# A change to a kernel

A Trainium2 kernel in raw Bass. Each change is traced through the code before it is run; then its result is given, and at the end why.

## The inputs

From the reference program:

~~~python
kernel_name = 'mk_gnn_ffn_d1_gnn_r8_d13a0a'
~~~

The reference program's inputs, by name, type and shape:

~~~text
x: float32 [6250, 256]
src: int32 [206250]
dst: int32 [206250]
edge_type_8: int32 [206250]
node_type_5: int32 [6250]
L0_gnn_basis0: float32 [4, 256, 256]
L0_gnn_comp0: float32 [8, 4]
L0_gnn_root0: float32 [256, 256]
L0_gnn_bias0: float32 [256]
L0_gnn_basis1: float32 [4, 256, 256]
L0_gnn_comp1: float32 [8, 4]
L0_gnn_root1: float32 [256, 256]
L0_gnn_bias1: float32 [256]
L0_gnn_lin_w: float32 [5, 256, 256]
L0_gnn_lin_b: float32 [5, 256]
L0_ffn_gamma: float32 [256]
L0_ffn_beta: float32 [256]
L0_ffn_Wr: float32 [256, 8]
L0_ffn_br: float32 [8]
L0_ffn_W1: float32 [8, 256, 512]
L0_ffn_b1: float32 [8, 512]
L0_ffn_W2: float32 [8, 512, 256]
L0_ffn_b2: float32 [8, 256]
~~~

## The kernel

This version passes the check below. Parts that the changes do not touch are left out, as marked.

~~~python
from contextlib import ExitStack
import itertools
import concourse.bass as bass
from concourse import mybir
ALU = mybir.AluOpType
ACT = mybir.ActivationFunctionType
AX = mybir.AxisListType
F32 = mybir.dt.float32
BF16 = mybir.dt.bfloat16
I32 = mybir.dt.int32
U32 = mybir.dt.uint32
P = 128
N, D, E, R, NBASIS, TYPES = 6250, 256, 206250, 8, 4, 5
EXPERTS, HID = 8, 512
EPS = 1e-5
HALVES = D // P
HCH = HID // P
BD = 64
SLOTS = BD * R
BLOCKS = -(-N // BD)
PAIRS = -(-N // P)
NPAD = PAIRS * P
LAST = N - (PAIRS - 1) * P
MEAN = E / N
START = 1
RUN = 3
BEHIND = 4
TILES = 18
CAP = TILES * P
EROWS, ECOLS = 110, E // 110
EWINDOWS = E // CAP + 2
PADLEN, PADROWS = EWINDOWS * CAP - E, 6
PADKEY = float(BLOCKS * SLOTS)
GROUP = 7
GROUPS = PAIRS // GROUP
PARTS = 3
MROWS = (BLOCKS + 1) * SLOTS
SPARE = BLOCKS * SLOTS + P
MIXES = R * NBASIS
STEPS = -(-E // P)
QUADS = SLOTS // P
MCOLS = D + 1
SPAN = 8
COLS = SPAN * R
TOP = SLOTS - COLS
FIELDS, FIELD = 4, 6
WORDS = (TILES - 2) // FIELDS
class Chain:
    def __init__(self, eng, sem):
        self.eng, self.sem, self.base, self.n = eng, sem, 0, 0
    def begin(self, base):
        self.base, self.n = base, 0
    def link(self, ins):
        self.n += 1
        ins.then_inc(self.sem, 1)
        self.eng.wait_ge(self.sem, self.base + self.n)
def build(nc, x, src, dst, etype, ntype, basis0, comp0, root0, bias0, basis1, comp1, root1, bias1,
          lin_w, lin_b, gamma, beta, Wr, br, W1, b1, W2, b2, out):
    with ExitStack() as ctx:
        def sb(name, shape, dt):
            return ctx.enter_context(nc.sbuf_tensor(name, shape, dt))
        def sem(name):
            return ctx.enter_context(nc.semaphore(name))
        def dram(name, shape, dt):
            return nc.dram_tensor(name, shape, dt, kind="Internal").ap()
# ... lines 66 to 99 left out
        ones_f = sb("ones_f", [P, P], F32)
        iota_b = sb("iota_b", [P, COLS], BF16)
        iota8 = sb("iota8", [P, EXPERTS], F32)
        pid = sb("pid", [P, 1], F32)
        hot = sb("hot", [P, 2, TILES, COLS], BF16)
        idx = sb("idx", [P, 2, TILES], I32)
        rel = sb("rel", [P, 2, TILES], F32)
        off = sb("off", [1, 2, WORDS], I32)
        inv = sb("inv", [P, 2, SLOTS], F32)
# ... lines 109 to 130 left out
        def carve(t, at, n):
            return t[:, at:at + n]
        GW = GROUP * D
# ... lines 134 to 165 left out
        before = x1[:, P:P + BLOCKS]
# ... lines 167 to 171 left out
        MW = QUADS * MCOLS
# ... lines 173 to 175 left out
        g_sum = carve(early, 3 * MW + 384, MCOLS)
        same = carve(early, 3 * MW + 648, P // 2).bitcast(BF16)
        below = carve(early, 3 * MW + 712, P)
        before_me = carve(early, 3 * MW + 840, P)
        g_key = carve(early, 3 * MW + 968, 1)
        g_srcf = carve(early, 3 * MW + 969, 1)
        g_src = carve(early, 3 * MW + 970, 1).bitcast(I32)
        g_dest = carve(early, 3 * MW + 971, 1).bitcast(I32)
        g_tmp = carve(early, 3 * MW + 972, 3)
        spare_row = carve(early, 3 * MW + 975, 1)
        in_window = carve(early, 2 * CAP, BLOCKS * TILES).rearrange("p (b t) -> p b t", t=TILES)
        general_i = sb("general_i", [1, 1], I32)
        last_tile = sb("last_tile", [1, BLOCKS], I32)
        last_count = sb("last_count", [1, 2, BLOCKS], I32)
        bank = [ctx.enter_context(nc.psum_tensor(f"bank{i}", [P, 512], F32)) for i in range(8)]
        S = bank[0:2]
        T, T2, C = bank[2], bank[3], bank[4]
        HP = bank[4:6]
        YP = bank[6:8]
        ROOTED = bank[5]
        LG = T2[:, 384:384 + EXPERTS]
        raw_in = [sem(f"raw_in{i}") for i in range(3)]
        s_const = sem("s_const")
        weights_in = sem("weights_in")
        basis_in = [sem(f"basis_in{i}") for i in range(2)]
        ffn_in = sem("ffn_in")
        edges_f = sem("edges_f")
        keys_out = sem("keys_out")
        srcs_out = sem("srcs_out")
        s_before = sem("s_before")
        s_count = sem("s_count")
        row_ready = sem("row_ready")
        rows_in = sem("rows_in")
        start_ready = sem("start_ready")
        win_in = sem("win_in")
        win_rel = sem("win_rel")
        win_T = sem("win_T")
        rel_copied = sem("rel_copied")
        idx_copied = sem("idx_copied")
        tables_ready = sem("tables_ready")
        same_ready = sem("same_ready")
        s_general = sem("s_general")
        tables_out = sem("tables_out")
        pool_waited = sem("pool_waited")
        sp_waited = sem("sp_waited")
        s_dve = sem("s_dve")
        mixed_ready = sem("mixed_ready")
        xg_in = [sem(f"xg_in{i}") for i in range(2)]
        g_stat = sem("g_stat")
        g_norm = sem("g_norm")
        g_var = sem("g_var")
        g_std = sem("g_std")
        ln_var = sem("ln_var")
        ln_std = sem("ln_std")
        margin_done = sem("margin_done")
        tanh_done = sem("tanh_done")
        g_hi = sem("g_hi")
        g_rest = sem("g_rest")
        g_mid = sem("g_mid")
        g_lo = sem("g_lo")
        g_T = sem("g_T")
        g_Tc = sem("g_Tc")
        g_out = [sem(f"g_out{i}") for i in range(2)]
        idx_in = [sem(f"idx_in{i}") for i in range(2)]
        gathered = [sem(f"gathered{k}") for k in range(TILES)]
        used = {k: sem(f"used{k}") for k in range(RUN - 1, TILES, RUN)}
        hot_ready = sem("hot_ready")
        sc_ready = sem("sc_ready")
        tr_done = sem("tr_done")
        relu_done = sem("relu_done")
        hT_done = sem("hT_done")
        feat_saved = sem("feat_saved")
        root_ps = sem("root_ps")
        root_added = sem("root_added")
        hi_done = sem("hi_done")
        rest_done = sem("rest_done")
        mid_done = sem("mid_done")
        lo_done = sem("lo_done")
        parts_out = sem("parts_out")
        inv_out = sem("inv_out")
        inv_in = [sem(f"inv_in{i}") for i in range(2)]
        node_in = sem("node_in")
        mask_done = sem("mask_done")
        bias_node_in = sem("bias_node_in")
        bias_mask_done = sem("bias_mask_done")
        bias_ps = sem("bias_ps")
        bias_added = sem("bias_added")
        bias_out = sem("bias_out")
# ... lines 264 to 281 left out
        N_WEIGHTS = 13
# ... lines 283 to 299 left out
        def summed(eng, G, h, back=0):
            eng.wait_ge(used[TILES - 1], G * 2 + (START + h + 1 - back))
        def is_general(eng):
            eng.wait_ge(general_known, 1)
            return eng.value_load(general_i[0:1, 0:1], min_val=0, max_val=1)
# ... lines 305 to 310 left out
        def _(sp):
# ... lines 312 to 316 left out
            def load_group(i, g):
                if g >= 2:
                    sp.wait_ge(g_norm, g - 1)
                if g == GROUPS - 1:
                    base = g * GROUP * P
                    sp.dma_start(xg[i][:, 0:GROUP - 1, :], x[base:base + (GROUP - 1) * P, :].rearrange(
                        "(t p) d -> p t d", p=P)).then_inc(xg_in[i], 16)
                    sp.dma_start(xg[i][0:LAST, GROUP - 1, :], x[N - LAST:N, :]).then_inc(xg_in[i], 16)
                else:
                    sp.dma_start(xg[i], x_g[g]).then_inc(xg_in[i], 16)
            def store_group(i, g):
                sp.wait_ge(g_hi, g + 1)
                sp.wait_ge(g_mid, g + 1)
                sp.wait_ge(g_lo, g + 1)
                sp.dma_start(tab_g[g], gparts[i].rearrange("p t q d -> p t (q d)")).then_inc(g_out[i], 16)
# ... lines 332 to 369 left out
            general = is_general(sp)
            def plain():
                sp.sem_inc(sp_waited, 1)
            def load_edges(h, G, p):
                summed(sp, G, h, back=2)
                plain()
                b = p * 2 + h
                with sp.If(general):
                    sp.dma_start(sums_sb[h], sums_d[bass.ds(b * SLOTS, SLOTS), :].rearrange(
                        "(q p) c -> p q c", p=P)).then_inc(sums_in[h], 16)
                with sp.Else():
                    load_tables(h, b)
            def general_sums(layer):
                sp.wait_ge(zeros_made, layer + 1)
                with sp.Fori(layer * (BLOCKS + 1), (layer + 1) * (BLOCKS + 1)) as b:
# ... lines 385 to 387 left out
                    sp.wait_ge(sums_cleared, b * 16 + 16)
                    plain()
                with sp.Fori(0, STEPS) as i:
                    for v, a in ((g_key, key_d), (g_srcf, src_d)):
                        sp.dma_start(v, a[bass.ds(i * P, P)].rearrange("(p a) -> p a", a=1)).then_inc(edge_in, 16)
                    sp.wait_ge(added, i * 16 + (layer * STEPS * 16 + 16))
                    plain()
            def load_tables(h, b):
                cut = bass.ds(b, 1)
                sp.dma_start(idx[:, h, :], idx_d[:, cut, :].rearrange("p a t -> p (a t)")).then_inc(idx_in[h], 16)
                sp.dma_start(rel[:, h, :], rel_d[:, cut, :].rearrange("p a t -> p (a t)")).then_inc(idx_in[h], 16)
                sp.dma_start(off[0:1, h, :], off_d[cut, :]).then_inc(idx_in[h], 16)
            def store_inv(p):
                sp.wait_ge(sc_ready, p * 2 + (START + 2))
                sp.dma_start(inv_p[bass.ds(p, 1), :, :], inv[0:1, :, :]).then_inc(inv_out, 16)
# ... lines 403 to 413 left out
            def load_expert(e):
                at = bass.ds(e, 1)
                sp.dma_start(w1_sb[:, at, :, :].rearrange("p e k h -> p (e k) h"),
                             W1[at, :, :].rearrange("e (k p) h -> p (e k) h", p=P)).then_inc(ffn_in, 16)
                sp.dma_start(w2_sb[:, at, :, :].rearrange("p e c d -> p (e c) d"),
                             W2[at, :, :].rearrange("e (c p) d -> p (e c) d", p=P)).then_inc(ffn_in, 16)
            def load_bias_nodes(p, n=P):
                sp.wait_ge(bias_out, 16 * (p + START))
                at = bass.ds(p * P, n)
                sp.dma_start(zn[0:n, :], x[at, :]).then_inc(bias_node_in, 16)
                sp.dma_start(ntrow[:, 0:n], ntype[at].partition_broadcast(TYPES)).then_inc(bias_node_in, 16)
            def first_layer(p):
                for h in range(2):
                    load_edges(h, p, p)
                store_inv(p - 1)
                load_bias_nodes(p - 1)
# ... lines 430 to 442 left out
            def load_inv(h, G, p):
                sp.wait_ge(sc_ready, G * 2 + (START + h - 1))
                sp.dma_start(inv[:, h, :], inv_p[bass.ds(p, 1), h, :].rearrange(
                    "a s -> (a s)").partition_broadcast(P)).then_inc(inv_in[h], 16)
            def load_nodes(p, n=P):
                sp.wait_ge(lin_acc, START + TYPES * p)
                at = bass.ds(p * P, n)
                sp.dma_start(xcur[0:n, :], typed_x_d[at, :]).then_inc(node_in, 16)
                sp.dma_start(ntcol[0:n, :], ntype[at].rearrange("(p a) -> p a", a=1)).then_inc(node_in, 16)
# ... lines 452 to 457 left out
            def store_out(r, n=P):
                sp.wait_ge(y_acc, 2 * START + (r + 1) * EXPERTS)
                sp.dma_start(out[bass.ds(r * P, n), :], o[0:n, :]).then_inc(out_done, 16)
            def second_layer(p, r=None):
                for h in range(2):
                    load_edges(h, p + PAIRS, p)
                    load_inv(h, p + PAIRS, p)
                    if h == 0 and r is not None:
                        store_out(r)
                load_nodes(p - 1)
# ... lines 468 to 473 left out
            for r in range(PAIRS - BEHIND + 1, PAIRS):
                store_out(r, LAST if r == PAIRS - 1 else P)
            sp.wait_ge(out_done, 16 * (START + PAIRS))
        @block.gpsimd
        def _(gp):
            def plain():
                gp.sem_inc(pool_waited, 1)
            gp.memset(padt[0], PADKEY)
# ... lines 482 to 487 left out
            gp.iota(limit_row[:, :], [[SLOTS, BLOCKS]], base=0, channel_multiplier=0,
                    allow_small_or_imprecise_dtypes=True)
            gp.iota(iota_b[:, :], [[1, COLS]], base=0, channel_multiplier=0,
                    allow_small_or_imprecise_dtypes=True)
            gp.iota(iota8[:, :], [[1, EXPERTS]], base=0, channel_multiplier=0,
# ... lines 493 to 514 left out
            def gather(layer, h, k):
                gp.indirect_dma_start(out=slot[:, k, :], out_offset=None, in_=table[layer],
                                      in_offset=bass.IndirectOffsetOnAxis(ap=idx[:, h, k:k + 1], axis=0)).then_inc(gathered[k], 16)
# ... lines 518 to 567 left out
        def _(act_):
            sc = nc.scalar
            def group_deviation(g):
                act_.wait_ge(g_var, g + 1)
                sc.activation(gvar[:, :], gvar[:, :], ACT.Sqrt, bias=eps_col[:, :]).then_inc(g_std, 1)
            def norm_group(i, g):
                act_.wait_ge(g_stat, g + 1)
                if g >= 2:
                    act_.wait_ge(g_Tc, g - 1)
                    act_.wait_ge(g_rest, g - 1)
                for t in range(GROUP):
                    last = sc.activation(xn[i][:, t, :], xg[i][:, t, :], ACT.Identity,
                                         bias=gshift[:, i, t:t + 1], scale=grstd[:, i, t:t + 1])
                last.then_inc(g_norm, 1)
            def group_hi(i, g):
                act_.wait_ge(g_norm, g + 1)
                if g >= 2:
                    act_.wait_ge(g_out[i], 8 * (g - i))
                sc.activation(gparts[i][:, :, 0, :], xn[i], ACT.Copy).then_inc(g_hi, 1)
            def group_mid(i, g):
                act_.wait_ge(g_rest, g + 1)
                sc.activation(gparts[i][:, :, 1, :], grest, ACT.Copy).then_inc(g_mid, 1)
            def turned_group(g):
                for j in range(4):
                    n = min(4, 2 * GROUP - 4 * j) // 2
                    act_.wait_ge(g_T, g * 4 + j + 1)
                    node = g * (GROUP * P) + j * 2 * P
                    for k in range(HALVES):
                        last = sc.activation(featT[:, k, node:node + n * P],
                                             bank[j][:, k * n * P:(k + 1) * n * P], ACT.Copy)
                last.then_inc(g_Tc, 1)
# ... lines 599 to 638 left out
            def relu(layer, G, p):
                if layer == 0:
                    act_.wait_ge(tr_done, G + 1)
                    act_.wait_ge(hT_done, p)
                    act_.wait_ge(feat_saved, START + p)
                else:
                    act_.wait_ge(root_added, p + 1)
                for k in range(HALVES):
                    summed_up = T[:, k * P:(k + 1) * P] if layer == 0 else hcur[:, k, :]
                    last = sc.activation(hcur[:, k, :], summed_up, ACT.Relu,
                                         bias=bias_sb[layer][:, k:k + 1])
                last.then_inc(relu_done, 1)
            def publish(p):
                act_.wait_ge(hT_done, p + 1)
                act_.wait_ge(parts_out, p * 16)
                sc.activation(parts[:, 0, :], T2[:, 0:D], ACT.Copy).then_inc(hi_done, 1)
                act_.wait_ge(rest_done, START + p + 1)
                sc.activation(parts[:, 1, :], rest[:, :], ACT.Copy).then_inc(mid_done, 1)
                act_.wait_ge(lo_done, START + p + 1)
                act_.wait_ge(mid_done, START + p + 1)
                act_.dma_start(tab_p[bass.ds(p, 1), :, :].rearrange("a p d -> (a p) d"),
                               parts[:, :, :].rearrange("p q d -> p (q d)")).then_inc(parts_out, 16)
                act_.wait_ge(bias_added, START + p + 1)
                act_.dma_start(typed_x_d[bass.ds(p * P, P), :], zn[:, :]).then_inc(bias_out, 16)
# ... lines 663 to 667 left out
            def gelu(r, e):
                act_.wait_ge(h_ps, r * EXPERTS + e + 1)
                if e >= 2:
                    act_.wait_ge(y_ps, r * EXPERTS + e - 1)
                for c in range(HCH):
                    last = sc.activation(act[:, e % 2, c, :], HP[e % 2][:, c * P:(c + 1) * P], ACT.Gelu,
                                         bias=b1_sb[:, e * HCH + c:e * HCH + c + 1])
                last.then_inc(h_act, 1)
            def deviation(q, i):
                act_.wait_ge(ln_var, q * 2 + i + 1)
                sc.activation(std[:, :], mv[:, 1:2], ACT.Sqrt, bias=eps_col[:, :]).then_inc(ln_std, 1)
# ... lines 679 to 718 left out
        def _(dve):
            v = nc.vector
            ch = Chain(dve, s_dve)
            chg = Chain(dve, s_general)
            def plain(at=0):
                v.memset(idle[:, at:at + 1], 0.0)
            dve.wait_ge(s_const, 3)
            B = slice(0, BLOCKS)
            def group_stats(i, g):
                dve.wait_ge(xg_in[i], 8 * (g - i) + 16 + (16 if g == GROUPS - 1 else 0))
                if g >= 2:
                    dve.wait_ge(g_norm, g - 1)
                plain()
                for t in range(GROUP):
                    last = v.bn_stats(gstats[:, t, :], xg[i][:, t, :])
                ch.link(last)
                plain()
                for t in range(GROUP):
                    last = v.bn_aggr(gmv[:, t, :], gstats[:, t, :])
                ch.link(last)
                v.tensor_copy(gvar[:, :], gmv[:, :, 1]).then_inc(g_var, 1)
            def group_scale(i, g):
                dve.wait_ge(g_std, g + 1)
                ch.link(v.reciprocal(grstd[:, i, :], gvar[:, :]))
                v.scalar_tensor_tensor(out=gshift[:, i, :], in0=gmv[:, :, 0], scalar=-1.0,
                                       in1=grstd[:, i, :], op0=ALU.mult, op1=ALU.mult).then_inc(g_stat, 1)
            def group_rest(i, g):
                dve.wait_ge(g_hi, g + 1)
                if g >= 1:
                    dve.wait_ge(g_mid, g)
                    dve.wait_ge(g_lo, g)
                v.tensor_tensor(grest, xn[i], gparts[i][:, :, 0, :], ALU.subtract).then_inc(g_rest, 1)
                dve.wait_ge(g_rest, g + 1)
            def group_mid(i, g):
                v.tensor_copy(gparts[i][:, :, 1, :], grest).then_inc(g_mid, 1)
            def group_lo(i, g):
                dve.wait_ge(g_mid, g + 1)
                v.tensor_tensor(gparts[i][:, :, 2, :], grest, gparts[i][:, :, 1, :],
                                ALU.subtract).then_inc(g_lo, 1)
# ... lines 758 to 770 left out
            def find_starts():
                dve.wait_ge(rows_in, 16)
                ch.link(v.tensor_scalar(rows, rows, limit_col[B, 0:1], None, ALU.is_lt))
                ch.link(v.tensor_reduce(found[B, 1:2], rows, AX.X, ALU.add))
                ch.link(v.scalar_tensor_tensor(out=found[B, 2:3], in0=found[B, 0:1], scalar=float(ECOLS),
                                               in1=found[B, 1:2], op0=ALU.mult, op1=ALU.add))
                v.tensor_copy(start_i[B, :], found[B, 2:3]).then_inc(start_ready, 1)
            def make_tables():
# ... lines 779 to 782 left out
                ch.link(v.tensor_scalar(low_i, first_i, R - 1, None, ALU.bitwise_and))
                v.memset(step, float(COLS))
                ch.link(v.tensor_tensor(bound, first_i, low_i, ALU.subtract))
                ch.link(v.tensor_scalar(bound, bound, float(TOP), None, ALU.min))
# ... lines 787 to 794 left out
                v.tensor_scalar(short[B, :], base[:, TILES - 1:TILES], float(TOP), None, ALU.is_lt)
                v.tensor_tensor(keys, keys, base.unsqueeze(2).broadcast_to([BLOCKS, TILES, P]),
                                ALU.subtract).then_inc(win_rel, 1)
                for j in range(TILES // 2):
# ... lines 799 to 803 left out
            def check_tables():
                ch.link(v.tensor_scalar(in_window, rel_all, 0.0, None, ALU.is_ge))
                ch.link(v.scalar_tensor_tensor(out=in_window, in0=rel_all, scalar=float(COLS), in1=in_window,
                                               op0=ALU.is_lt, op1=ALU.mult))
                v.tensor_copy(in_last[:, :], in_window[:, :, TILES - 1])
# ... lines 809 to 872 left out
                                           op0=ALU.mult, op1=ALU.add).then_inc(dest_ready, 1)
                    dve.wait_ge(edge_sum, n + 1)
                    v.tensor_copy(g_sum, T2[:, 0:MCOLS]).then_inc(edge_sum_out, 1)
                    assert chg.n == 3
            def mix_bases(layer, G, first=0, last_=MIXES, at=0):
                if first == 0:
                    if not isinstance(G, int) or G > 0:
                        dve.wait_ge(tr_done, G)
                    dve.wait_ge(sc_ready, G * 2 + (START + 2))
                for j in range(first, last_):
                    r, b = divmod(j, NBASIS)
                    s = comp_sb[layer][:, r * NBASIS + b:r * NBASIS + b + 1]
                    if r == 0:
                        ins = v.tensor_scalar(mixed[:, b, :, :], scaled[:, at, :, r, :], s, None, ALU.mult)
                    else:
                        ins = v.scalar_tensor_tensor(out=mixed[:, b, :, :], in0=scaled[:, at, :, r, :],
                                                     scalar=s, in1=mixed[:, b, :, :], op0=ALU.mult, op1=ALU.add)
                    if b == NBASIS - 1 and r < R - 1:
                        ch.link(ins)
                if last_ == MIXES:
                    ins.then_inc(mixed_ready, 1)
            def one_hots(layer, h, G):
                with dve.If(general):
                    pass
                with dve.Else():
                    dve.wait_ge(idx_in[h], G * 48 + 48)
                    summed(dve, G, h, back=2)
                    if layer == 0:
                        for k in range(TILES):
                            last = v.tensor_scalar(hot[:, h, k, :], iota_b[:, :], rel[:, h, k:k + 1], None,
                                                   ALU.is_equal)
                    else:
                        last = v.tensor_tensor(hot[:, h, :, :],
                                               iota_b[:, :].unsqueeze(1).broadcast_to([P, TILES, COLS]),
                                               rel[:, h, :].unsqueeze(2).broadcast_to([P, TILES, COLS]),
                                               ALU.is_equal)
                    last.then_inc(hot_ready, 1)
            def scale(layer, h, G, p, at=0):
                summed(dve, G, h)
                iv = inv[:, h, :]
                if layer == 0:
                    dve.wait_ge(inv_out, p * 16)
                    ch.link(v.tensor_scalar(iv, C[:, :], 1.0, None, ALU.max))
                    ch.link(v.reciprocal(iv, iv))
                else:
                    dve.wait_ge(inv_in[h], p * 16 + 16)
                if h == 0:
                    dve.wait_ge(mixed_ready, G if layer == 0 or isinstance(p, int) and p == 0 else G - 1)
                for k in range(HALVES):
                    last = v.tensor_tensor(
                        scaled[:, at, k, :, h * BD:(h + 1) * BD].rearrange("p r n -> p n r"),
                        S[k][:, :].rearrange("p (n r) -> p n r", r=R),
                        iv.rearrange("p (n r) -> p n r", r=R), ALU.mult)
                last.then_inc(sc_ready, 1)
            def save(p):
                dve.wait_ge(root_ps, p + 1)
                v.tensor_copy(featT[:, :, bass.ds(p * P, P)],
                              ROOTED[:, 0:D].rearrange("p (k n) -> p k n", k=HALVES)).then_inc(feat_saved, 1)
                dve.wait_ge(hi_done, p + 1)
                dve.wait_ge(mid_done, START + p)
                dve.wait_ge(lo_done, START + p)
                v.tensor_tensor(rest[:, :], T2[:, 0:D], parts[:, 0, :], ALU.subtract).then_inc(rest_done, 1)
                dve.wait_ge(mid_done, START + p + 1)
                v.tensor_tensor(parts[:, 2, :], rest[:, :], parts[:, 1, :], ALU.subtract).then_inc(lo_done, 1)
                dve.wait_ge(bias_ps, p + 1)
                v.tensor_tensor(zn[:, :], YP[0][:, 0:D], zn[:, :], ALU.add).then_inc(bias_added, 1)
            def bias_mask(p):
                dve.wait_ge(bias_node_in, p * 32 + 32)
                v.tensor_scalar(tmaskT[0:TYPES, :], ntrow[:, :], pid[0:TYPES, 0:1], None,
                                ALU.is_equal).then_inc(bias_mask_done, 1)
            def layer_norm(dst_, src_, count):
                plain()
                ch.link(v.bn_stats(stats[:, :], src_))
                plain()
                v.bn_aggr(mv[:, :], stats[:, :]).then_inc(ln_var, 1)
                dve.wait_ge(ln_std, count)
                ch.link(v.reciprocal(rstd[:, :], std[:, :]))
                return v.tensor_scalar(dst_, src_, mv[:, 0:1], rstd[:, 0:1], ALU.subtract, ALU.mult)
            def add_root(p):
                dve.wait_ge(tr_done, p + (PAIRS + 1))
                v.tensor_tensor(hcur[:, :, :], T[:, 0:D].rearrange("p (k n) -> p k n", k=HALVES),
                                featT[:, :, bass.ds(p * P, P)], ALU.add).then_inc(root_added, 1)
            def masks(p):
                dve.wait_ge(node_in, p * 32 + 32)
                v.tensor_scalar(tmask[:, :], iota8[:, 0:TYPES], ntcol[:, 0:1], None,
                                ALU.is_equal).then_inc(mask_done, 1)
                dve.wait_ge(mask_done, p + 1)
            def typed(q):
                for j in range(TYPES):
                    dve.wait_ge(lin_ps, q * TYPES + j + 1)
                    acc = xcur if j == 0 else x1
                    v.scalar_tensor_tensor(out=x1[:, :], in0=YP[j % 2][:, 0:D], scalar=tmask[:, j:j + 1],
                                           in1=acc[:, :], op0=ALU.mult, op1=ALU.add).then_inc(lin_acc, 1)
                    dve.wait_ge(lin_acc, START + q * TYPES + j + 1)
                dve.wait_ge(znT_done, START + q)
                ch.link(layer_norm(zn[:, :], x1[:, :], q * 2 + 1))
                layer_norm(zn[:, :], zn[:, :], q * 2 + 2).then_inc(zn_done, 1)
            def margin(p):
                dve.wait_ge(lg_done, p + 1)
                v.tensor_tensor(lg[:, :], LG, br_sb[:, :], ALU.add).then_inc(lg_read, 1)
                dve.wait_ge(lg_read, p + 1)
                plain()
                ch.link(v.max(top[:, :], lg[:, :]))
                plain()
                ch.link(v.max_index(topi[:, :], top[:, :], lg[:, :]))
                v.tensor_copy(topf[:, :], topi[:, 0:2])
                v.tensor_tensor(soft[:, 0:1], top[:, 0:1], top[:, 1:2], ALU.subtract).then_inc(margin_done, 1)
            def route(p):
                dve.wait_ge(tanh_done, p + 1)
                v.tensor_scalar(soft[:, 2:3], soft[:, 1:2], 0.5, 0.5, ALU.mult, ALU.add)
                ch.link(v.tensor_scalar(soft[:, 3:4], soft[:, 1:2], -0.5, 0.5, ALU.mult, ALU.add))
                v.tensor_scalar(wfull[:, 2, :], iota8[:, :], topf[:, 0:1], soft[:, 2:3], ALU.is_equal, ALU.mult)
                ch.link(v.tensor_scalar(wfull[:, 1, :], iota8[:, :], topf[:, 1:2], soft[:, 3:4],
                                        ALU.is_equal, ALU.mult))
            def take_weights(p):
                v.tensor_tensor(wfull[:, 0, :], wfull[:, 2, :], wfull[:, 1, :], ALU.add).then_inc(wf_done, 1)
                dve.wait_ge(wf_done, p + 1)
            def expert(r, e):
                dve.wait_ge(y_ps, r * EXPERTS + e + 1)
                if e == 0:
                    dve.wait_ge(out_done, r * 16 + 16 * START)
                    plain(2)
                acc = x1 if e == 0 else o
                v.scalar_tensor_tensor(out=o[:, :], in0=YP[e % 2][:, 0:D], scalar=wfull[:, 0, e:e + 1],
                                       in1=acc[:, :], op0=ALU.mult, op1=ALU.add).then_inc(y_acc, 1)
                dve.wait_ge(y_acc, r * EXPERTS + (2 * START + e + 1))
            def add_biases(r):
                dve.wait_ge(b2_ps, r + 1)
                v.tensor_tensor(o[:, :], o[:, :], T[:, 0:D], ALU.add).then_inc(b2_added, 1)
                dve.wait_ge(b2_added, START + r + 1)
            def first_layer():
                one_hots(0, 0, 0)
                one_hots(0, 1, 0)
                for h in range(2):
                    scale(0, h, 0, 0)
                    if h == 0:
                        one_hots(0, 0, 1)
                mix_bases(0, 0)
                one_hots(0, 1, 1)
                bias_mask(0)
                base = ch.base + ch.n
                def body(p, more=True):
                    scale(0, 0, p, p)
                    if more:
                        one_hots(0, 0, p + 1)
                    scale(0, 1, p, p)
                    save(p - 1)
                    mix_bases(0, p)
                    if more:
                        one_hots(0, 1, p + 1)
                    bias_mask(p)
                per = 4 + (R - 1)
                with dve.Fori(1, PAIRS - 1) as p:
                    ch.begin(p * per + (base - per))
                    body(p)
                    assert ch.n == per, ch.n
                ch.begin(base + per * (PAIRS - 2))
                body(PAIRS - 1, more=False)
                save(PAIRS - 1)
            def second_layer():
                def body(at, a=None, r=None, y=None, x=None):
                    if x is not None:
                        plain(1)
                        one_hots(1, 0, x + PAIRS)
                    if r is not None:
                        expert(r, 0)
                    if a is not None:
                        masks(a)
                        add_root(a)
                    if r is not None:
                        expert(r, 1)
                    if a is not None:
                        typed(a)
                    if r is not None:
                        expert(r, 2)
                    if y is not None:
                        scale(1, 1, y + PAIRS, y, at)
                        mix_bases(1, y + PAIRS, 0, 4, at)
                    if a is not None:
                        margin(a)
                    if y is not None:
                        mix_bases(1, y + PAIRS, 4, 8, at)
                    if r is not None:
                        expert(r, 3)
                    if a is not None:
                        route(a)
                    for e, (first, last_) in ((4, (8, 16)), (5, (16, 24))):
                        if y is not None:
                            mix_bases(1, y + PAIRS, first, last_, at)
                        if r is not None:
                            expert(r, e)
                    if x is not None:
                        plain(3)
                        one_hots(1, 1, x + PAIRS)
                    if r is not None:
                        expert(r, 6)
                    if x is not None:
                        scale(1, 0, x + PAIRS, x, 1 - at)
                    if r is not None:
                        add_biases(r)
                        expert(r, 7)
                    if a is not None:
                        take_weights(a)
                    if y is not None:
                        mix_bases(1, y + PAIRS, 24, MIXES, at)
                plain(1)
                one_hots(1, 0, PAIRS)
                plain(3)
                one_hots(1, 1, PAIRS)
                scale(1, 0, PAIRS, 0)
                body(0, y=0, x=1)
                body(1, a=0, y=1, x=2)
                base = ch.base + ch.n
                per = 5 + 4 + (R - 1)
                with dve.Fori(1, PAIRS // 2) as p2:
                    for at in range(2):
                        p = p2 * 2 + at
                        ch.begin(p * per + (base - 2 * per))
                        body(at, a=p - 1, r=p - 2, y=p, x=p + 1)
                        assert ch.n == per, ch.n
                ch.begin(base + per * (PAIRS - 3))
                body(0, a=PAIRS - 2, r=PAIRS - 3, y=PAIRS - 1)
                body(1, a=PAIRS - 1, r=PAIRS - 2)
                body(0, r=PAIRS - 1)
            dve.wait_ge(weights_in, 16 * N_WEIGHTS)
            dve.wait_ge(tables_out, 48)
            with dve.If(general):
                general_sums(0)
            first_layer()
            with dve.If(general):
# ... lines 1103 to 1105 left out
        def _(pe):
# ... lines 1107 to 1111 left out
            def turn_group(i, g):
                pe.wait_ge(g_norm, g + 1)
                pe.wait_ge(g_Tc, g)
                for j in range(4):
                    n = min(4, 2 * GROUP - 4 * j) // 2
                    for k in range(HALVES):
                        for a in range(n):
                            last = t.transpose(bank[j][:, (k * n + a) * P:(k * n + a + 1) * P],
                                               xn[i][:, 2 * j + a, k * P:(k + 1) * P], ident[:, :])
                    last.then_inc(g_T, 1)
# ... lines 1122 to 1148 left out
            def general_sums(layer):
                with pe.Fori(0, STEPS) as i:
                    n = i + layer * STEPS
                    pe.wait_ge(edge_in, n * 32 + 32)
                    t.matmul(T[:, 0:P], g_key.broadcast_to([P, P]), ident[:, :], start=True,
                             stop=True).then_inc(key_row, 1)
                    pe.wait_ge(same_ready, n + 1)
# ... lines 1156 to 1161 left out
            def aggregate_general(layer, h, G):
                pe.wait_ge(sc_ready, G * 2 + (START + h))
                pe.wait_ge(sums_in[h], G * 16 + 16)
                for q in range(QUADS):
                    at = slice(q * P, (q + 1) * P)
                    if layer == 0:
                        t.matmul(C[:, at], sums_sb[h][:, q, D:MCOLS].broadcast_to([P, P]), ident[:, :],
                                 start=True, stop=True)
                    for f in range(HALVES):
                        last = t.transpose(S[f][:, at], sums_sb[h][:, q, f * P:(f + 1) * P], ident[:, :])
                last.then_inc(used[TILES - 1], 1)
            loads = itertools.count()
            class Block:
                def __init__(self, layer, n, h=None):
                    b = n - layer * BLOCKS
                    static = isinstance(n, int)
                    self.layer, self.k = layer, 0
                    self.one = bass.ds(b & 1, 1) if h is None else slice(h, h + 1)
                    self.at = slice(b, b + 1) if static else bass.ds(b, 1)
                    pe.wait_ge(sc_ready, n + START)
                    pe.wait_ge(hot_ready, n + 1)
                    self.full = 16 * n + 16 if static else pe.snap(n * 16 + 16, min_val=16)
                def more(self, count):
                    for k in range(self.k, self.k + count):
                        self.tile(k)
                    self.k += count
                def tile(self, k):
                    field = (k - 1) % FIELDS
                    if k == TILES - 1:
                        at = slice(TOP, SLOTS)
                        full = pe.value_load(last_count[0:1, self.layer, self.at], min_val=16, max_val=32 * BLOCKS)
                    elif k == 0:
                        at, full = slice(0, COLS), self.full
                    else:
                        if field == 0:
                            self.word = pe.alloc_register(f"word{next(loads)}")
# ... lines 1198 to 1200 left out
                        col = (col >> (FIELD * field)) & (SLOTS - R)
                        at, full = bass.ds(col.with_bounds(min_val=0, max_val=TOP), COLS), self.full
                    oh = hot[:, self.one, k, :]
                    pe.wait_ge(gathered[k], full)
# ... lines 1205 to 1207 left out
                    for f in range(HALVES):
                        for q in range(PARTS):
                            last = t.matmul(S[f][:, at],
                                            slot[:, k, q * D + f * P:q * D + (f + 1) * P], oh,
                                            start=(k == 0 and q == 0), stop=(k == TILES - 1 and q == PARTS - 1),
                                            skip_group_check=True)
                    if k % RUN == RUN - 1:
                        last.then_inc(used[k], 1)
            class WholeBlock:
                def __init__(self, layer, G, h):
                    self.args, self.done = (layer, h, G), False
                def more(self, count):
                    if not self.done:
                        aggregate_general(*self.args)
                    self.done = True
            def transform(layer, G, p):
                pe.wait_ge(mixed_ready, G + 1)
                if layer == 0:
                    pe.wait_ge(relu_done, START + p)
                elif not isinstance(p, int) or p > 1:
                    pe.wait_ge(b2_added, p)
                for o_ in range(HALVES):
                    n = 0
                    for k in range(HALVES):
# ... lines 1232 to 1234 left out
                        for b in range(NBASIS):
                            n += 1
                            last = t.matmul(T[:, o_ * P:(o_ + 1) * P], basis_sb[:, b, k, o_ * P:(o_ + 1) * P],
                                            mixed[:, b, k, :], start=(layer == 1 and n == 1),
                                            stop=(n == NBASIS * HALVES))
                last.then_inc(tr_done, 1)
            def turn(p):
# ... lines 1242 to 1253 left out
                pe.wait_ge(bias_added, START + p)
                t.matmul(YP[0][:, 0:D], tmaskT[:, :], linb_sb[:, :], start=True, stop=True).then_inc(bias_ps, 1)
            def typed(q, j, r):
                if j == 0:
                    pe.wait_ge(relu_done, START + q + (PAIRS + 1))
                    pe.wait_ge(mask_done, q + 1)
                if j >= 2:
                    pe.wait_ge(lin_acc, START + q * TYPES + (j - 1))
                elif r is not None:
                    pe.wait_ge(y_acc, r * EXPERTS + (2 * START + 1 + j))
                Y = YP[j % 2][:, 0:D]
                t.matmul(Y, hcur[:, 0, :], linw_sb[:, j, 0, :], start=True, stop=False)
                last = t.matmul(Y, hcur[:, 1, :], linw_sb[:, j, 1, :], start=False, stop=True)
                last.then_inc(lin_ps, 1)
            def turn_normed(q):
                pe.wait_ge(zn_done, q + 1)
                for k in range(HALVES):
                    last = t.transpose(T2[:, k * P:(k + 1) * P], zn[:, k * P:(k + 1) * P], ident[:, :])
                last.then_inc(znT_done, 1)
            def logits(q):
                pe.wait_ge(xnext_done, q + 1)
                if not isinstance(q, int) or q > 0:
                    pe.wait_ge(lg_read, q)
                for k in range(HALVES):
                    last = t.matmul(LG, xnext[:, k, :], wr_sb[:, k, :], start=(k == 0), stop=(k == HALVES - 1))
                last.then_inc(lg_done, 1)
            def up(r, e, half):
                if half == 0 and e == 0:
                    pe.wait_ge(xnT_done, r + 1)
                if half == 0 and e >= 2:
                    pe.wait_ge(h_act, r * EXPERTS + (e - 1))
                for c in range(half * 2, half * 2 + 2):
                    for k in range(HALVES):
                        last = t.matmul(HP[e % 2][:, c * P:(c + 1) * P], w1_sb[:, e, k, c * P:(c + 1) * P],
                                        xnT[:, k, :], start=(k == 0), stop=(k == HALVES - 1))
                if half == 1:
                    last.then_inc(h_ps, 1)
            def down(r, e, half, q):
                if half == 0:
                    pe.wait_ge(h_act, r * EXPERTS + (e + 1))
                    if e in (2, 3) and q is not None:
                        pe.wait_ge(lin_acc, START + (q + 1) * TYPES)
                    else:
                        pe.wait_ge(y_acc, r * EXPERTS + (2 * START + e - 1))
                for c in range(half * 2, half * 2 + 2):
                    last = t.matmul(YP[e % 2][:, 0:D], act[:, e % 2, c, :], w2_sb[:, e, c, :],
                                    start=(c == 0), stop=(c == HCH - 1))
                if half == 1:
                    last.then_inc(y_ps, 1)
            def dense(block_of=None, a=None, r=None, y=None, x=None):
                def ups(e, tiles=0):
                    if r is not None:
                        up(r, e, 0)
                        up(r, e, 1)
                    more(tiles)
                def downs(e, tiles=0):
                    if r is not None:
                        down(r, e, 0, a)
                        down(r, e, 1, a)
                    more(tiles)
                def open_block(p, h):
                    return block_of(p, h).more if p is not None else lambda count: None
                more = lambda count: None
                ups(0)
# ... lines 1318 to 1348 left out
                if r is not None:
                    pe.wait_ge(wfT_done, r + 1)
                    pe.wait_ge(root_added, PAIRS if a is None else a + 1)
                    t.matmul(T[:, 0:D], wfT[:, :], b2_sb[:, :], start=True, stop=True).then_inc(b2_ps, 1)
                downs(6, RUN)
# ... lines 1354 to 1378 left out
            def weights_ready():
                pe.wait_ge(basis_in[1], 16)
                pe.wait_ge(ffn_in, 16 * (2 * EXPERTS + 1))
                pe.wait_ge(feat_saved, START + PAIRS)
            def second_layer(block_of):
                block_of(0, 0).more(TILES)
                weights_ready()
                dense(block_of, y=0, x=1)
                dense(block_of, a=0, y=1, x=2)
                with pe.Fori(2, PAIRS - 1) as p:
                    dense(block_of, a=p - 1, r=p - 2, y=p, x=p + 1)
                dense(block_of, a=PAIRS - 2, r=PAIRS - 3, y=PAIRS - 1)
                dense(a=PAIRS - 1, r=PAIRS - 2)
# ... lines 1392 to 1397 left out
_INS = ['x', 'src', 'dst', 'edge_type_8', 'node_type_5', 'L0_gnn_basis0', 'L0_gnn_comp0', 'L0_gnn_root0',
# ... lines 1399 to 1401 left out
def kernel(**inputs):
# ... lines 1403 to 1408 left out
    for name in _INS:
        a = _np.ascontiguousarray(inputs[name])
        arrays[f"in_{name}_dram"] = a
        args.append(nc.dram_tensor(f"in_{name}_dram", a.shape, _mybir.dt.from_np(a.dtype), kind="ExternalInput").ap())
    args.append(nc.dram_tensor("out_0_dram", (N, D), _mybir.dt.float32, kind="ExternalOutput").ap())
# ... lines 1414 to 1417 left out
~~~

## The check

Each version is built for the chip and then run in the instruction-level simulator with its race detector on. The run must end, and the outputs must be finite and agree with the reference within bounds. A version can fail by a data race, a semaphore race, a deadlock, NaN or inf, wrong values, a read of memory that it has not written, or a refusal by the build. The simulator fills memory that was never written with NaN and refuses most reads of bytes that still belong to an earlier tile. The race detector takes semaphore waits and drains, with what follows from them, as order. Queue order serves between TensorE's matmuls and transposes, except in the row-tile case below; on another engine it does not order a compute instruction's write after an earlier compute instruction's read, whatever the distance. It also counts as data races, when nothing orders them, two engines on one PSUM bank and 32-partition quadrant, reads included; two matmuls from different row tiles of one tiling mode into one bank and quadrant; and two Pool instructions in which different Q7 cores both read or both write the same 16 partitions, the cores being counted from each operand's start partition. A wait on an engine's compute instruction covers its earlier compute instructions. Most reads of SBUF or PSUM bytes last written under another tensor's name are refused, padding included.

## Change 1, to the kernel above

~~~diff
--- before.py
+++ after.py
@@ -239,6 +239,7 @@
         idx_in = [sem(f"idx_in{i}") for i in range(2)]
         gathered = [sem(f"gathered{k}") for k in range(TILES)]
         used = {k: sem(f"used{k}") for k in range(RUN - 1, TILES, RUN)}
+        rel_shown = sem("rel_shown")
         hot_ready = sem("hot_ready")
         sc_ready = sem("sc_ready")
         tr_done = sem("tr_done")
@@ -891,20 +892,23 @@
                         ch.link(ins)
                 if last_ == MIXES:
                     ins.then_inc(mixed_ready, 1)
-            def one_hots(layer, h, G):
+            def one_hots(h, G, bank_free=None):
                 with dve.If(general):
                     pass
                 with dve.Else():
                     dve.wait_ge(idx_in[h], G * 48 + 48)
                     summed(dve, G, h, back=2)
-                    if layer == 0:
+                    if bank_free is None:
                         for k in range(TILES):
                             last = v.tensor_scalar(hot[:, h, k, :], iota_b[:, :], rel[:, h, k:k + 1], None,
                                                    ALU.is_equal)
                     else:
+                        near = bank_free[:, D:D + TILES]
+                        v.tensor_copy(near, rel[:, h, :]).then_inc(rel_shown, 1)
+                        dve.wait_ge(rel_shown, (G - (PAIRS + 3)) * 2 + (h + 1))
                         last = v.tensor_tensor(hot[:, h, :, :],
                                                iota_b[:, :].unsqueeze(1).broadcast_to([P, TILES, COLS]),
-                                               rel[:, h, :].unsqueeze(2).broadcast_to([P, TILES, COLS]),
+                                               near.unsqueeze(2).broadcast_to([P, TILES, COLS]),
                                                ALU.is_equal)
                     last.then_inc(hot_ready, 1)
             def scale(layer, h, G, p, at=0):
@@ -987,11 +991,14 @@
             def take_weights(p):
                 v.tensor_tensor(wfull[:, 0, :], wfull[:, 2, :], wfull[:, 1, :], ALU.add).then_inc(wf_done, 1)
                 dve.wait_ge(wf_done, p + 1)
-            def expert(r, e):
+            def expert(r, e, x=None):
                 dve.wait_ge(y_ps, r * EXPERTS + e + 1)
                 if e == 0:
                     dve.wait_ge(out_done, r * 16 + 16 * START)
                     plain(2)
+                if x is not None:
+                    plain(1 + 2 * (e % 2))
+                    one_hots(e % 2, x + PAIRS, YP[e % 2])
                 acc = x1 if e == 0 else o
                 v.scalar_tensor_tensor(out=o[:, :], in0=YP[e % 2][:, 0:D], scalar=wfull[:, 0, e:e + 1],
                                        in1=acc[:, :], op0=ALU.mult, op1=ALU.add).then_inc(y_acc, 1)
@@ -1001,25 +1008,25 @@
                 v.tensor_tensor(o[:, :], o[:, :], T[:, 0:D], ALU.add).then_inc(b2_added, 1)
                 dve.wait_ge(b2_added, START + r + 1)
             def first_layer():
-                one_hots(0, 0, 0)
-                one_hots(0, 1, 0)
+                one_hots(0, 0)
+                one_hots(1, 0)
                 for h in range(2):
                     scale(0, h, 0, 0)
                     if h == 0:
-                        one_hots(0, 0, 1)
+                        one_hots(0, 1)
                 mix_bases(0, 0)
-                one_hots(0, 1, 1)
+                one_hots(1, 1)
                 bias_mask(0)
                 base = ch.base + ch.n
                 def body(p, more=True):
                     scale(0, 0, p, p)
                     if more:
-                        one_hots(0, 0, p + 1)
+                        one_hots(0, p + 1)
                     scale(0, 1, p, p)
                     save(p - 1)
                     mix_bases(0, p)
                     if more:
-                        one_hots(0, 1, p + 1)
+                        one_hots(1, p + 1)
                     bias_mask(p)
                 per = 4 + (R - 1)
                 with dve.Fori(1, PAIRS - 1) as p:
@@ -1031,11 +1038,11 @@
                 save(PAIRS - 1)
             def second_layer():
                 def body(at, a=None, r=None, y=None, x=None):
-                    if x is not None:
+                    if r is not None:
+                        expert(r, 0, x)
+                    elif x is not None:
                         plain(1)
-                        one_hots(1, 0, x + PAIRS)
-                    if r is not None:
-                        expert(r, 0)
+                        one_hots(0, x + PAIRS)
                     if a is not None:
                         masks(a)
                         add_root(a)
@@ -1060,10 +1067,10 @@
                         if y is not None:
                             mix_bases(1, y + PAIRS, first, last_, at)
                         if r is not None:
-                            expert(r, e)
-                    if x is not None:
+                            expert(r, e, x if e == 5 else None)
+                    if r is None and x is not None:
                         plain(3)
-                        one_hots(1, 1, x + PAIRS)
+                        one_hots(1, x + PAIRS)
                     if r is not None:
                         expert(r, 6)
                     if x is not None:
@@ -1076,9 +1083,9 @@
                     if y is not None:
                         mix_bases(1, y + PAIRS, 24, MIXES, at)
                 plain(1)
-                one_hots(1, 0, PAIRS)
+                one_hots(0, PAIRS)
                 plain(3)
-                one_hots(1, 1, PAIRS)
+                one_hots(1, PAIRS)
                 scale(1, 0, PAIRS, 0)
                 body(0, y=0, x=1)
                 body(1, a=0, y=1, x=2)
~~~

### Trace

1. Hunks in order.
 - A semaphore `rel_shown` is added.
 - `one_hots(layer, h, G)` becomes `one_hots(h, G, bank_free=None)`. With a bank it copies `rel[:, h, :]` into PSUM columns D:D+TILES of that bank, waits `rel_shown`, and compares against that copy. Without one it takes the 18-instruction `tensor_scalar` loop, now also in layer 1.
 - `expert(r, e, x=None)` may run `plain` and `one_hots(e % 2, x + PAIRS, YP[e % 2])` before its accumulate.
 - The `first_layer` calls drop the layer argument.
 - `body` moves the h=0 masks into `expert(r, 0, x)` and the h=1 masks into `expert(r, 5, x)` when r is set. With r None the old places stay.
 - The two calls before the second layer's bodies lose the layer argument.

2. Arguments. Old `one_hots(0, 1, 0)` was layer 0, h=1, G=0, and the new `one_hots(1, 0)` is h=1, G=0. Old `(0, 0, 1)` becomes `(0, 1)`, meaning h=0, G=1; old `(0, 1, 1)` becomes `(1, 1)`; the body calls become `(0, p + 1)` and `(1, p + 1)`. In layer 2, `one_hots(0, PAIRS)` and `one_hots(1, PAIRS)` are h=0 and h=1 with G=49. Each block gets exactly one mask build: x=1 and x=2 come through bodies with r None, and x=3..48 through `expert`. The loop `dve.Fori(1, PAIRS // 2)` runs p2=1..23, so p=2..47 and x=3..48. `hot_ready` therefore rises by one per block in the same block order.

3. The tensor_scalar loop in layer 2 for x=0..2 reads `rel[:, h, k:k + 1]` as a per-partition scalar and writes `hot[:, h, k, :]`. The values equal those of the broadcast comparison. `last.then_inc(hot_ready, 1)` sits on the last of the 18, and a wait on it covers the earlier ones.

4. The count for `rel_shown`: the wait is `(G - (PAIRS + 3)) * 2 + (h + 1)`. First trip p=2, x=3, G=52: h=0 waits 1 after the first increment, and h=1 waits 2 after the second. Middle trip p=24, x=25, G=74: 22*2 + 1 = 45. Earlier trips x=3..24 gave 44 increments and the new one makes 45. Last trip x=48, G=97: 45*2 + 2 = 92, which is 46 trips times two. The value is never negative. Only VectorE increments and waits, so no other increment can meet the wait. On the general path the whole Else arm is skipped, increments and waits alike.

5. Legality of the new operands. `near = bank_free[:, D:D + TILES]` is columns 256..273 of a [128, 512] fp32 bank, inside 512. The Trainium skill's PSUM page lets VectorE write 4-byte dtypes to PSUM, and both `rel` and the bank are F32. The same page warns that a second PSUM tensor input reads as zeros. Here `in0` is `iota_b` in SBUF and only `near` is in PSUM, so a single input comes from PSUM. The output `hot` is in SBUF. Both operands broadcast to [P, TILES, COLS]. The copied bytes are written under the bank's own name immediately before the read, and `dve.wait_ge(rel_shown, ...)` separates the write from that read.

6. Does TensorE touch YP[0] while `near` is written or read at e=0? Before: `dve.wait_ge(y_ps, r * EXPERTS + e + 1)` precedes the copy, so `down(r, 0, ...)` has finished. After: the next printed write to YP[0] is `typed(q, 0, r)`, which waits `y_acc >= r*8 + 2 + 1 + 0`, i.e. r*8+3. Expert 0 takes the counter to r*8 + 2 + 0 + 1 = r*8+3, on an instruction issued after the copy and the comparison. For r=0 that is 3, for r=45 it is 363. A wait on a VectorE instruction covers earlier ones, so the bank is private throughout. Every trip that passes x and r also passes a, so `typed` is always that next printed writer.

7. The same for YP[1] at e=5. `down(r, 5)` ends at `y_ps` = r*8+6, which `expert` waits for. The next printed writer, `down(r, 7)`, waits `y_acc >= r*8 + 2 + 7 - 1` = r*8+8, and expert 5 reaches r*8 + 2 + 5 + 1 = r*8+8. Parts of `dense` are left out. No printed ScalarE line in layer 2 reads YP.

8. Are the expert sums damaged? The copy changes columns 256..273, while `YP[e % 2][:, 0:D]` covers 0..255. TensorE writes to YP only at 0:D. A later `start=True` matmul clears written bits across the bank, not data, by the PSUM page, and nothing accumulates into `near`. The comparison reads only what the copy stored.

9. Same-engine reuse. The next copy into `near` of one bank comes a trip later, a write after VectorE's own earlier read, which queue order does not settle. `dve.wait_ge(y_acc, r * EXPERTS + (2 * START + e + 1))` at the end of the same `expert` waits for the accumulate issued after the comparison and so covers that read. The memsets `plain(1)`, `plain(2)`, `plain(3)` use separate idle columns, and repeats inside `expert` are separated by those same waits.

10. `rel` and `hot` reuse. SyncE reloads `rel[:, h, :]` after `summed(sp, G, h, back=2)`, which needs TensorE to have finished the previous block in that half. That block waited on `hot_ready`, incremented after the copy from `rel`. Overwriting `hot[:, h]` is guarded by `summed(dve, G, h, back=2)`, unchanged.

11. Could the move deadlock at h=0? The masks for (x,0) now follow `y_ps` of (r,0). TensorE consumes them in `Block`, which also waits `sc_ready >= n + START`. For n = 2G that needs `scale(1, 1, y + PAIRS, ...)`, issued by VectorE after expert 2. TensorE therefore cannot have placed block (x,0) ahead of `down(r, 0)` even in the passing order, whatever the unseen part of `dense` holds. The block (y,1) needs only masks built in the previous trip.

12. Could it deadlock at h=1? The masks for (x,1) move ahead of accumulate 5. Their wait `summed(..., back=2)` needs block (y,1), which `scale(1, 1, y + PAIRS, y, at)` has already waited for. `idx_in[1]` comes from `load_edges(1, ...)`. The old `one_hots(1, 1, x + PAIRS)` stood before expert 6, so no store of this r could precede that load in the passing order. The load can depend on accumulate 5 only through `y_acc`, and SyncE's only printed use of it is `store_out`, which needs all eight experts. The wait is therefore satisfiable before accumulate 5 too.

13. At h=0, `out_done` for r is now waited before `idx_in[0]`. `out_done >= r*16 + 16` concerns the store of r-1, whose experts ended a trip earlier. SyncE's `load_edges` for (x,0) precedes `store_out` inside `second_layer`, and its condition is the block (y,0), summed in the previous trip and already required by `scale(1, 0, ...)` there. Neither wait hangs on the masks. `ch` counts are unaffected, as `one_hots` makes no link, so `assert ch.n == per` holds.

14. Weighing. No ordering, count or operand fault was found. The riskiest access is VectorE's copy into the free columns of YP[0] beside TensorE's writes to that bank. It is closed by the `y_ps` wait before it and `typed`'s wait on `y_acc` after it. What remains is the unseen part of `dense`, but any TensorE write to YP there already had to be ordered around the accumulate it would otherwise corrupt. The forecast is a pass.

Verdict before the run: it passes the check (chance of passing: 88 in 100).

### Result

The version passed the check. It also gave the right result on a Trainium2 chip.

## Why change 1 passed

A near version failed with a data race:

~~~text
PsumBankConflict: PSUM bank conflict (core 0): PE WRITE(bank2) and the earlier DVE READ(bank2) both use PSUM bank 2, partitions 0-31, and nothing orders them: the earlier instruction is DVE instruction #4231 and engine PE is only synchronized with DVE instructions through #4227.
Prior Instruction I-2599 : DVE TensorTensor out=[dt.bfloat16@hot_set:[[2304, 128], [1, 1152]]] in=[dt.bfloat16@iota_b_set:[[64, 128], [0, 18], [1, 64]], dt.float32@bank2_set+256:[[512, 128], [1, 18], [0, 64]]] op=AluOpType.is_equal  update:S[hot_ready]++1
[cut]
~~~

From that version to this one (the hunks that bear on the fault; 4 others are left out):

~~~diff
--- before.py
+++ after.py
@@ -195,5 +195,4 @@
         ROOTED = bank[5]
         LG = T2[:, 384:384 + EXPERTS]
-        rel_ps = T[:, D:D + 2 * TILES].rearrange("p (a t) -> p a t", a=2)
         raw_in = [sem(f"raw_in{i}") for i in range(3)]
         s_const = sem("s_const")
@@ -900,15 +899,15 @@
                     dve.wait_ge(idx_in[h], G * 48 + 48)
                     summed(dve, G, h, back=2)
-                    if layer == 0:
+                    if bank_free is None:
                         for k in range(TILES):
                             last = v.tensor_scalar(hot[:, h, k, :], iota_b[:, :], rel[:, h, k:k + 1], None,
                                                    ALU.is_equal)
                     else:
-                        v.tensor_copy(rel_ps[:, h, :], rel[:, h, :]).then_inc(rel_shown, 1)
-                        dve.wait_ge(rel_shown, (G - PAIRS) * 2 + (h + 1))
-                        plain(1 + 2 * h)
+                        near = bank_free[:, D:D + TILES]
+                        v.tensor_copy(near, rel[:, h, :]).then_inc(rel_shown, 1)
+                        dve.wait_ge(rel_shown, (G - (PAIRS + 3)) * 2 + (h + 1))
                         last = v.tensor_tensor(hot[:, h, :, :],
                                                iota_b[:, :].unsqueeze(1).broadcast_to([P, TILES, COLS]),
-                                               rel_ps[:, h, :].unsqueeze(2).broadcast_to([P, TILES, COLS]),
+                                               near.unsqueeze(2).broadcast_to([P, TILES, COLS]),
                                                ALU.is_equal)
                     last.then_inc(hot_ready, 1)
@@ -993,9 +992,12 @@
                 v.tensor_tensor(wfull[:, 0, :], wfull[:, 2, :], wfull[:, 1, :], ALU.add).then_inc(wf_done, 1)
                 dve.wait_ge(wf_done, p + 1)
-            def expert(r, e):
+            def expert(r, e, x=None):
                 dve.wait_ge(y_ps, r * EXPERTS + e + 1)
                 if e == 0:
                     dve.wait_ge(out_done, r * 16 + 16 * START)
                     plain(2)
+                if x is not None:
+                    plain(1 + 2 * (e % 2))
+                    one_hots(e % 2, x + PAIRS, YP[e % 2])
                 acc = x1 if e == 0 else o
                 v.scalar_tensor_tensor(out=o[:, :], in0=YP[e % 2][:, 0:D], scalar=wfull[:, 0, e:e + 1],
@@ -1037,9 +1039,9 @@
             def second_layer():
                 def body(at, a=None, r=None, y=None, x=None):
-                    if x is not None:
+                    if r is not None:
+                        expert(r, 0, x)
+                    elif x is not None:
                         plain(1)
-                        one_hots(1, 0, x + PAIRS)
-                    if r is not None:
-                        expert(r, 0)
+                        one_hots(0, x + PAIRS)
                     if a is not None:
                         masks(a)
@@ -1066,8 +1068,8 @@
                             mix_bases(1, y + PAIRS, first, last_, at)
                         if r is not None:
-                            expert(r, e)
-                    if x is not None:
+                            expert(r, e, x if e == 5 else None)
+                    if r is None and x is not None:
                         plain(3)
-                        one_hots(1, 1, x + PAIRS)
+                        one_hots(1, x + PAIRS)
                     if r is not None:
                         expert(r, 6)
~~~

The easiest place to break is the comparison's read of `near`, which puts a VectorE read in a PSUM bank that TensorE keeps rewriting. The code keeps it private from both sides. `dve.wait_ge(y_ps, r * EXPERTS + e + 1)` lets `down` finish first. The next printed writers then wait on an accumulate issued after the comparison: `typed` j=0 for YP[0] at `y_acc` r*8+3, which is expert 0's value, and `down(r, 7)` for YP[1] at r*8+8, which is expert 5's.

The near version put the copies in `rel_ps = T[:, D:D + 2 * TILES]`, and T is `bank[2]`. Its message names the DVE TensorTensor reading `bank2_set+256` with `update:S[hot_ready]`, which is the h=0 comparison (#4231), while PE knew DVE only through #4227. Columns 256 onward do not matter: the check's rule, which the PSUM page states as a hazard of bank and quadrant, forbids the two engines together even on disjoint columns. The TensorE write that collided waited neither on that comparison nor on a later VectorE instruction. Which writer of T it was is not named; `transform` is likely. It waits on `mixed_ready`, which the last `mix_bases` of the body before can raise, and the near `body` then opens with `plain(1)`, the copy, `plain(1 + 2 * h)` and the comparison, which fit #4228 to #4231 behind #4227. The `b2_ps` matmul does not fit, because its wait on `root_added` at a + 1 is met only by `add_root(a)`, issued after the h=0 comparison of that body. The hunks that move the copy into `YP[e % 2]` inside `expert` supply the order, and the calls made without a bank no longer read PSUM at all.

The trace in hindsight. Step 6 decided it, with step 7 as its twin: y_ps before, y_acc after. Recounted: START=1 gives r*8+3 for `typed` j=0 and for expert 0 (3 at r=0, 363 at r=45), and r*8+8 for `down(r, 7)` and expert 5. rel_shown ends at 92 after 46 trips, x=3..48. `sc_ready` at n + START, with one count given in advance, does need `scale` of (y,1), as step 11 says. The result agrees with the unseen order of `dense` on which steps 6 and 7 leaned. Step 14's remark that an unseen writer "already had to be ordered" follows from the earlier version's pass: the scratch lies between the waits that precede the accumulate and the accumulate itself, so what ordered a writer against the accumulate also orders it against the scratch. Step 12's load order rested partly on unseen SyncE calls.

To carry over. When VectorE scratch is placed in spare columns of a PSUM bank, check that the next TensorE write to that whole bank waits on the last scratch read or on a VectorE compute instruction issued after it, and that the scratch write follows the previous TensorE write.
